# A change to a kernel

A Trainium2 kernel in raw Bass. Each change is traced through the code before it is run; then its result is given, and at the end why.

## The inputs

From the reference program:

~~~python
kernel_name = 'mk_seq_preln_d1_jaxref_r2_0b256b'
~~~

The reference program's inputs, by name, type and shape:

~~~text
L0_attn_x: float32 [8, 2048, 512]
L0_attn_A_log: float32 [512, 16]
L0_attn_D: float32 [512]
L0_attn_x_proj_w: float32 [96, 512]
L0_attn_dt_proj_w: float32 [512, 64]
L0_attn_dt_proj_b: float32 [512]
L0_ffn_weight_q: int8 [512, 512]
L0_ffn_weight_scale: float32 [512]
L0_ffn_bias: float32 [512]
~~~

## The kernel

This version passes the check below. Parts that the changes do not touch are left out, as marked.

~~~python
import concourse.bass as bass
from concourse import mybir
from contextlib import ExitStack
PERIOD = 1000
PLACES = {
        "act_b": (-254, -225, -223, -180, -180, -169, -139, -106, -105, -62, -29, 24, 33, 33, 72, 72, 108,
        108, 146, 157, 241, 241, 241, 241, 252, 361, 367, 382, 382, 385, 401, 518, 554, 554, 554, 555, 564,
        565, 582, 590, 675, 700),
        "add_b": (1370,),
        "add_c": (2141,),
        "aggr0": (-1134,),
        "amax": (1155,),
        "ascale": (1263,),
        "b_c": (-452,),
        "bc_out": (-478,),
        "bias_p": (20000, 20001, 20002, 20003),
        "carry": (32, 51, 110, 154, 208, 294, 329, 354, 528, 560, 594, 645, 663, 754, 829, 932),
        "centre": (1370, 1370, 1371, 1380),
        "d_t": (-442, -407, -375, -369),
        "decay": (-186, -185, -149, -113, -61, -58, -33, -7, -6, 30, 37, 37, 37, 37, 62, 62, 62, 109, 129,
        139, 142, 142, 142, 142, 180, 197, 197, 197, 222, 222, 222, 280, 280, 284, 299, 303, 347, 347, 414,
        470, 472, 509, 515, 515, 520, 530, 530, 537, 600, 633, 635, 635, 662, 662, 662, 662, 662, 662, 662,
# ... lines 23 to 79 left out
FIRST = {
# ... lines 81 to 152 left out
LAST = {
# ... lines 154 to 196 left out
def build(nc, cs, dg, b4, x, a_log, d_skip, wxp, wdt, dt_b, wq, ws, bias, out):
# ... lines 198 to 202 left out
    ALU = mybir.AluOpType
    ACT = mybir.ActivationFunctionType
    B, LB, D, NS = x.shape[0], 2048, 512, 16
    L = 512
    T = L // 128
    KB = D // 128
    NCH = B * LB // L
    CPB = LB // L
    END = NCH - 1
    MAGIC = 12582912.0
    NX = 4
    ROWS = {2: 4, 5: 4, 8: 4, 11: 4, 14: 4, 15: 2}
    DIAG = tuple(ROWS)
    SCALED = tuple(n for n in range(NS) if ROWS.get(n, 0) < T)
    BYACT = tuple((n, j) for n in SCALED for j in range(ROWS.get(n, 0), T))
    NPB = 3
    NXP = 1
    NXA = T - NXP
    NB, NDG = len(SCALED), len(DIAG)
    W = NDG * T * 128
    NA, ND, NG, NR = 7, 3, 2, 4
    xf = x.rearrange("b l d -> (b l) d")
    of = out.rearrange("b l d -> (b l) d")
    AX = mybir.AxisListType
    ctx = ExitStack()
    with ctx:
        def sb(name, shape, dt=fp32):
            return ctx.enter_context(nc.sbuf_tensor(name, shape, dt))
        def ps(name, shape, dt=fp32):
            return ctx.enter_context(nc.psum_tensor(name, shape, dt))
        def sem(name):
            return ctx.enter_context(nc.semaphore(name))
        X = [sb(f"X{i}", [128, T, D]) for i in range(NX)]
        XN = [sb(f"XN{i}", [128, T, D]) for i in range(2)]
        DEL = [sb(f"DEL{i}", [128, KB, L]) for i in range(2)]
        CB = sb("CB", [128, 4 * NG, L])
        XT = sb("XT", [128, KB, L])
        XP = sb("XP", [97, L])
        BC = [sb(f"BC{i}", [128, T, NS]) for i in range(2)]
        A = [sb(f"A{i}", [128, KB, L]) for i in range(NA)]
        DB = [sb(f"DB{i}", [128, T, D]) for i in range(ND)]
        DG = sb("DG", [128, NR, T, 128])
        CAR = sb("CAR", [128, NS, KB])
        C = sb("C", [128, T, D])
        QT = sb("QT", [128, T, KB, 128], bf16)
        ST = sb("ST", [128, T, 6])
        MV = sb("MV", [128, T, 2])
        SX = sb("SX", [128, 3, T])
        SM = sb("SM", [128, 4, T])
        PW = sb("PW", [128, 4, T])
        RO = sb("RO", [128, 4, T])
        AM = sb("AM", [128, 4, T])
        ones = sb("ones", [128, 128])
        eps = sb("eps", [128, 2])
        idf = sb("idf", [128, 128])
        wqb = sb("wqb", [128, KB, D], bf16)
        wxs = sb("wxs", [128, KB, 96])
        wds = sb("wds", [97, D])
        al = sb("al", [128, KB, NS])
        ae = sb("ae", [128, KB, NS])
        an = sb("an", [128, KB, NS])
        dd = sb("dd", [128, KB, 128])
        dks = sb("dks", [128, KB])
        wsb = sb("wsb", [128, D])
        bib = sb("bib", [128, D])
        one = sb("one", [1, 128], bf16)
        big = sb("big", [1, D], bf16)
        CQ = C[:, 0:T // 2, :].rearrange("p t d -> p (t d)").bitcast(int16)
        CT = C[:, T // 2:T, :].rearrange("p t d -> p (t d)").bitcast(int16).rearrange("p (b r) -> p b r", r=128)
        PB = [ps(f"PB{i}", [128, L]) for i in range(NPB)]
        Y = [ps(f"Y{i}", [128, D]) for i in range(T)]
        PM = ps("PM", [128, 512])
        s_w = sem("s_w")
        s_w2 = sem("s_w2")
        s_w3 = sem("s_w3")
        s_xl = [sem(f"s_xl{i}") for i in range(NX)]
        s_x0 = [sem(f"s_x0{j}") for j in range(T)]
        s_id = sem("s_id")
        s_one = sem("s_one")
        s_zero = sem("s_zero")
        s_zd = [sem(f"s_zd{i}") for i in range(2)]
        s_ae = sem("s_ae")
        s_an = sem("s_an")
        s_wb = sem("s_wb")
        s_db = sem("s_db")
        s_car = sem("s_car")
        s_mul = sem("s_mul")
        s_mg = sem("s_mg")
        s_cs = sem("s_cs")
        s_cb = [sem(f"s_cb{i}") for i in range(NG)]
        s_dgs = sem("s_dgs")
        s_dgl = [sem(f"s_dgl{i}") for i in range(NR)]
        s_dd = sem("s_dd")
        s_dy = sem("s_dy")
        s_y = sem("s_y")
        s_exp = sem("s_exp")
        s_tb = sem("s_tb")
        s_th = sem("s_th")
        s_scan = sem("s_scan")
        s_bn = sem("s_bn")
        s_ag = sem("s_ag")
        s_nm = sem("s_nm")
        s_sq = sem("s_sq")
        s_rs = sem("s_rs")
        s_sh = sem("s_sh")
        s_lv = sem("s_lv")
        s_st = sem("s_st")
        s_xn = sem("s_xn")
        s_xnp = sem("s_xnp")
        s_xt = sem("s_xt")
        s_xe = sem("s_xe")
        s_xd = sem("s_xd")
        s_xp = sem("s_xp")
        s_xpe = sem("s_xpe")
        s_bct = sem("s_bct")
        s_bce = sem("s_bce")
        s_dt = sem("s_dt")
        s_del = sem("s_del")
        s_dlt = sem("s_dlt")
        s_du = sem("s_du")
        s_c = sem("s_c")
        s_cl = sem("s_cl")
        s_am = sem("s_am")
        s_la = sem("s_la")
        s_ro = sem("s_ro")
        s_ir = sem("s_ir")
        s_qu = sem("s_qu")
        s_as = sem("s_as")
        s_k = sem("s_k")
        s_pv = sem("s_pv")
        s_z = sem("s_z")
        s_zm = sem("s_zm")
        s_ep = sem("s_ep")
        s_big = sem("s_big")
        s_qt = sem("s_qt")
        s_tr = sem("s_tr")
        s_qe = sem("s_qe")
        s_mm = sem("s_mm")
        s_o = sem("s_o")
        s_xb = sem("s_xb")
        s_fp = sem("s_fp")
        s_fv = sem("s_fv")
        s_end = sem("s_end")
        s_oa = sem("s_oa")
        s_op = sem("s_op")
        s_b4 = sem("s_b4")
        s_xo = [sem(f"s_xo{i}") for i in range(2)]
        s_ab = [sem(f"s_ab{i}") for i in range(2)]
        s_ac = [sem(f"s_ac{i}") for i in range(2)]
        block = ctx.enter_context(nc.Block())
        def bank(p, i):
            return PM if p else Y[i]
        def bank_q(p, j):
            return PM if p < END else Y[j]
        def place(name, i, p):
            if p == 0 and i < len(FIRST.get(name, ())):
                return FIRST[name][i]
            if p == END and name in LAST:
                return PERIOD * p + LAST[name][i]
            return PERIOD * p + PLACES[name][i]
        def run(**tasks):
            for _, name, i, p in sorted((place(name, i, p), name, i, p) for name in tasks
                                        for i in range(len(PLACES[name])) for p in range(NCH)):
                tasks[name](p, i)
        def car_done(s):
            full, k = divmod(s + 1, NS)
            return (full - full // CPB) * NS + (k if full % CPB != CPB - 1 else 0)
        def scaled(s):
            full, k = divmod(s + 1, NS)
            return full * NB + len([n for n in SCALED if n < k])
        def loaded(p):
            return 16 * (p // NX + (1 if p % NX else 0))
        def rows(p):
            return XN[(p + 1) % 2] if p == END else C
        def diag_unit(e):
            return NS * (e // NDG) + DIAG[e % NDG]
        def scaled_unit(m):
            return NS * (m // NB) + SCALED[m % NB]
        @block.sync
        def _(sp):
            def load(p):
                i = p % NX
                if p >= NX:
                    sp.wait_ge(s_xo[(p - NX) % 2], 16 * ((p - NX) // 2 + 1))
                    sp.wait_ge(s_c, T * (p - NX + 1))
                sp.dma_start(X[i][:, :, :], xf[p * L:(p + 1) * L, :].rearrange("(t p) d -> p t d", p=128))\
                  .then_inc(s_xl[i], 16)
            def later(p):
                if p >= 2:
                    load(p)
            def store_c(p):
                sp.wait_ge(s_xpe, p + 1)
                if p >= 2:
                    for q in range(4 * p - 4 - NG, 4 * p - 4):
                        sp.wait_ge(s_cb[q % NG], 16 * (q // NG + 1))
                sp.dma_start(cs[p % 2], XP[80:96, :]).then_inc(s_cs, 16)
            def load_c(p, q):
                sp.wait_ge(s_cs, 16 * (p + 1))
                i = 4 * p + q
                if i >= NG:
                    sp.wait_ge(s_mul, 4 * (i - NG) + 4)
                sp.dma_start(CB[:, 4 * (i % NG):4 * (i % NG) + 4, :],
                             cs[p % 2, 4 * q:4 * q + 4, :].partition_broadcast(128)).then_inc(s_cb[i % NG], 16)
            def store_g(p):
                sp.wait_ge(s_bce, p + 1)
                if p <= 1:
                    sp.wait_ge(s_zd[p], 16)
                if p >= 2:
                    for e in range(NDG * (p - 2), NDG * (p - 1)):
                        sp.wait_ge(s_dgl[e % NR], 16 * (e // NR + 1))
                diagonals = dg[p % 2, 0:128 * (W + 1)].rearrange("(p w) -> p w", w=W + 1)[:, 0:W]\
                    .rearrange("p (n j c) -> p n j c", n=NDG, c=128)
                for d, n in enumerate(DIAG):
                    sp.dma_start(diagonals[:, d, :, 0], BC[p % 2][:, :, n], allow_slow_non_contiguous=True)\
                      .then_inc(s_dgs, 16)
            def load_g(p, d):
                e = NDG * p + d
                sp.wait_ge(s_dgs, 16 * NDG * (p + 1))
                if e >= NR:
                    sp.wait_ge(s_tb, 4 * diag_unit(e - NR) + 4)
                elif e == NR - 1:
                    sp.wait_ge(s_zd[1], 16)
                sp.dma_start(DG[:, e % NR, :, :],
                             dg[p % 2, 0:128 * W].rearrange("(p n j c) -> p n j c", p=128, n=NDG, c=128)[:, d, :, :])\
                  .then_inc(s_dgl[e % NR], 16)
            def put_x(p):
                if p == END:
                    return
                sp.wait_ge(s_y, T * (p + 1))
                sp.dma_start(of[p * L:(p + 1) * L, :].rearrange("(t p) d -> p t d", p=128), X[p % NX][:, :, :])\
                  .then_inc(s_xo[p % 2], 16)
            def turn(p):
                if p == END:
                    return
                sp.wait_ge(s_c, T * (p + 1))
                sp.dma_start_transpose(CT, CQ).then_inc(s_tr, 16)
            def blank(i, r):
                sp.dma_start(dg[i, 0:128 * W].rearrange("(p n w) -> p n w", p=128, n=NDG),
                             DG[:, r, :, :].rearrange("p j c -> p (j c)").unsqueeze(1).broadcast_to([128, NDG, T * 128]))\
                  .then_inc(s_zd[i], 16)
# ... lines 443 to 452 left out
            def late(p, i):
                if p:
                    return
                if i == 1:
                    blank(1, NR - 1)
# ... lines 458 to 467 left out
            def put_last(p, j):
                if p == END:
                    sp.wait_ge(s_fp if j < 2 else s_fv, j % 2 + 1)
                    sp.dma_start(of[p * L + j * 128:p * L + (j + 1) * 128, :], rows(p)[:, j, :]).then_inc(s_end, 16)
            run(put_last=put_last, late=late, turn=lambda p, i: turn(p), load=lambda p, i: later(p), store_c=lambda p, i: store_c(p), load_c=load_c,
                store_g=lambda p, i: store_g(p), load_g=load_g, put_x=lambda p, i: put_x(p))
# ... lines 474 to 480 left out
        def _(gp):
# ... lines 482 to 493 left out
            gp.wait_ge(s_one, 1)
            gp.affine_select(out=idf[:, :], in_=ones[:, :], compare_op=ALU.is_equal, fill=0.0,
                             base=0, pattern=[[-1, 128]], channel_multiplier=1).then_inc(s_id, 1)
            def shift0(p):
                gp.wait_ge(s_rs, p + 1)
                if p >= 1:
                    gp.wait_ge(s_xn, NXA * p)
                gp.tensor_tensor(SM[:, 3, :], SM[:, 2, :], SM[:, 1, :], ALU.mult).then_inc(s_sh, 1)
            def xn_p(p, i):
                j = NXA + i
                if i == 0:
                    gp.wait_ge(s_sh, p + 1)
                    if p >= 2:
                        gp.wait_ge(s_tb, 4 * NS * (p - 1))
                gp.tensor_scalar(XN[p % 2][:, j, :], X[p % NX][:, j, :], SM[:, 2, j:j + 1], SM[:, 3, j:j + 1],
                                 ALU.mult, ALU.add).then_inc(s_xnp, 1)
                if p == 0 and i == NXP - 1:
                    skip()
            def skip():
                gp.wait_ge(s_ae, 1)
                gp.tensor_scalar(an[:, :, :], ae[:, :, :], -1.0, 1.0, ALU.mult, ALU.mult).then_inc(s_an, 1)
                gp.wait_ge(s_id, 1)
                gp.wait_ge(s_w, 80)
                for g in range(KB):
                    gp.tensor_scalar(dd[:, g, :], idf[:, :], dks[:, g:g + 1], 1.0, ALU.mult, ALU.mult).then_inc(s_dd, 1)
            def ascale(p):
                if p >= 1:
                    gp.wait_ge(s_st, p)
                gp.wait_ge(s_ir, p + 1)
                gp.tensor_tensor(PW[:, 3, :], PW[:, 1, :], RO[:, 3, :], ALU.mult).then_inc(s_qu, 1)
                gp.wait_ge(s_qu, p + 1)
                gp.tensor_tensor(RO[:, 1, :], PW[:, 3, :], RO[:, 2, :], ALU.add).then_inc(s_as, 1)
                gp.wait_ge(s_as, p + 1)
                gp.wait_ge(s_pv, p + 1)
                gp.tensor_tensor(AM[:, 0, :], RO[:, 0, :], RO[:, 1, :], ALU.mult).then_inc(s_z, 1)
                gp.wait_ge(s_z, p + 1)
                if p >= 1:
                    gp.wait_ge(s_oa, T * p)
                gp.tensor_scalar(AM[:, 1, :], AM[:, 0, :], 2e-6 * D, 1.0 / (254.0 * D), ALU.max, ALU.mult).then_inc(s_zm, 1)
            def step(p):
                if p == END:
                    gp.wait_ge(s_st, p)
                gp.wait_ge(s_k, p + 1)
                gp.tensor_tensor(AM[:, 3, :], AM[:, 2, :], RO[:, 0, :], ALU.mult).then_inc(s_st, 1)
            def times_c(k, n):
                s = NS * k + n
                if s == NS * NCH - 1:
                    gp.wait_ge(s_cb[s // 4 % NG], 16 * (s // 4 // NG + 1))
                    for g in range(KB):
                        gp.wait_ge(s_scan, 4 * s + g + 1)
                        gp.tensor_tensor(A[s % NA][:, g, :], A[s % NA][:, g, :], CB[:, s % (4 * NG), :],
                                         ALU.mult).then_inc(s_mg, 1)
                    return
                if k % CPB != CPB - 1:
                    gp.wait_ge(s_car, car_done(s))
                else:
                    gp.wait_ge(s_scan, 4 * (s + 1))
                gp.wait_ge(s_cb[s // 4 % NG], 16 * (s // 4 // NG + 1))
                gp.tensor_tensor(A[s % NA][:, :, :], A[s % NA][:, :, :],
                                 CB[:, s % (4 * NG), :].unsqueeze(1).broadcast_to([128, KB, L]), ALU.mult).then_inc(s_mul, 1)
            def centre(p, j):
                if p == END:
                    return
                if j == 0:
                    gp.wait_ge(s_st, p + 1)
                    gp.wait_ge(s_nm, p + 1)
                gp.tensor_scalar(CQ[:, j * D:(j + 1) * D], X[p % NX][:, j, :], SX[:, 1, j:j + 1], AM[:, 3, j:j + 1],
                                 ALU.add, ALU.mult).then_inc(s_c, 1)
            def scale_p(p):
                if p == END:
                    return
                gp.wait_ge(s_oa, T * (p + 1))
                gp.wait_ge(s_w3, 32)
                gp.tensor_tensor(C[:, :, :], C[:, :, :], wsb[:, :].unsqueeze(1).broadcast_to([128, T, D]), ALU.mult)\
                  .then_inc(s_op, 1)
            def add_b(p):
                if p == END:
                    return
                if p == 0:
                    gp.wait_ge(s_b4, 16)
                gp.wait_ge(s_xo[p % 2], 16 * (p // 2 + 1))
                gp.dma_start(of[p * L:(p + 1) * L, :].rearrange("(p t) d -> p (t d)", p=128),
                             b4.rearrange("t d -> (t d)").partition_broadcast(128), accum_op=ALU.add).then_inc(s_ab[p % 2], 16)
            def add_c(p):
                if p == END:
                    return
                gp.wait_ge(s_op, p + 1)
                gp.wait_ge(s_ab[p % 2], 16 * (p // 2 + 1))
                gp.dma_start(of[p * L:(p + 1) * L, :].rearrange("(t p) d -> p t d", p=128), C[:, :, :],
                             accum_op=ALU.add).then_inc(s_ac[p % 2], 16)
            def bias_p(p, j):
                if p == END:
                    gp.wait_ge(s_cl, T)
                    gp.wait_ge(s_w3, 32)
                    gp.tensor_tensor(X[p % NX][:, j, :], X[p % NX][:, j, :], bib[:, :], ALU.add).then_inc(s_xb, 1)
            def last_p(p, j):
                if p == END:
                    gp.wait_ge(s_o, j + 1)
                    gp.wait_ge(s_xb, j + 1)
                    gp.tensor_tensor(rows(p)[:, j, :], rows(p)[:, j, :], X[p % NX][:, j, :], ALU.add).then_inc(s_fp, 1)
            run(bias_p=bias_p, last_p=last_p, shift0=lambda p, i: shift0(p), xn_p=xn_p, ascale=lambda p, i: ascale(p), step=lambda p, i: step(p), centre=centre,
                times_c=times_c, scale_p=lambda p, i: scale_p(p), add_b=lambda p, i: add_b(p), add_c=lambda p, i: add_c(p))
        @block.scalar
        def _(act):
            act.preload_act_table_set("natural_log_exp_and_others")
            def decay(k, i):
                n, g = divmod(i, KB)
                s = NS * k + n
                if n == 0:
                    act.wait_ge(s_del, KB * k + g + 1)
                    if k == 0:
                        act.wait_ge(s_an, 1)
                if g == 0 and s >= NA:
                    act.wait_ge(s_th, 4 * (s - NA + 1))
                act.activation(A[s % NA][:, g, :], DEL[k % 2][:, g, :], ACT.Exp, scale=an[:, g, n:n + 1])\
                   .then_inc(s_exp, 1)
            def carry(k, n):
                s = NS * k + n
                if k % CPB != CPB - 1:
                    act.wait_ge(s_scan, 4 * (s + 1))
                    act.activation(CAR[:, n, :], A[s % NA][:, :, L - 1], ACT.Copy).then_inc(s_car, 1)
            def act_b(k, i):
                n, j = BYACT[i]
# ... lines 617 to 621 left out
                if j == ROWS.get(n, 0):
                    if m >= ND:
                        act.wait_ge(s_tb, 4 * scaled_unit(m - ND) + 4)
                i = act.activation(DB[m % ND][:, j, :], XN[k % 2][:, j, :], ACT.Copy, scale=BC[k % 2][:, j, n:n + 1])
                if j == T - 1:
                    i.then_inc(s_db, 1)
            def log0(p):
                act.wait_ge(s_ag, T * (p + 1))
                if p == 0:
                    act.wait_ge(s_one, 3)
                else:
                    act.wait_ge(s_sh, p)
                act.activation(SM[:, 0, :], MV[:, :, 1], ACT.Ln, bias=eps[:, 0:1]).then_inc(s_ep, 1)
                act.activation(SM[:, 1, :], MV[:, :, 0], ACT.Copy, scale=-1.0).then_inc(s_ep, 1)
            def rstd0(p):
                act.wait_ge(s_ep, 2 * p + 2)
                if p >= 1:
                    act.wait_ge(s_xn, NXA * p)
                    act.wait_ge(s_xnp, NXP * p)
                act.activation(SM[:, 2, :], SM[:, 0, :], ACT.Exp, scale=-0.5).then_inc(s_rs, 1)
            def square(p, j):
                act.wait_ge(s_y, T * p + j + 1)
                if j == 0:
                    act.wait_ge(s_wb, 2)
                    if p == END:
                        act.wait_ge(s_tb, 4 * NS * p)
                    elif p >= 1:
                        act.wait_ge(s_ac[(p - 1) % 2], 16 * ((p - 1) // 2 + 1))
                        act.wait_ge(s_pv, p)
                act.activation(rows(p)[:, j, :], X[p % NX][:, j, :], ACT.Square, bias=SX[:, 0, j:j + 1], scale=-float(D),
                               accum_out=SX[:, 2, j:j + 1]).then_inc(s_sq, 1)
            def var1(p):
                act.wait_ge(s_sq, T * (p + 1))
                if p >= 1:
                    act.wait_ge(s_c, T * p)
                    act.wait_ge(s_st, p)
                act.activation(PW[:, 0, :], SX[:, 2, :], ACT.Ln, bias=eps[:, 0:1], scale=1.0 / D ** 3).then_inc(s_lv, 1)
                act.activation(SX[:, 1, :], SX[:, 0, :], ACT.Copy, scale=-1.0 / D).then_inc(s_nm, 1)
                act.wait_ge(s_lv, p + 1)
                act.activation(RO[:, 0, :], PW[:, 0, :], ACT.Exp, scale=-0.5).then_inc(s_pv, 1)
            def root(p):
                act.wait_ge(s_am, p + (T if p == END else 1))
                if p >= 1:
                    act.wait_ge(s_as, p)
                act.activation(PW[:, 2, :], PW[:, 1, :], ACT.Ln, bias=eps[:, 1:2]).then_inc(s_la, 1)
                act.wait_ge(s_la, p + 1)
                act.activation(RO[:, 2, :], PW[:, 2, :], ACT.Exp, scale=0.5).then_inc(s_ro, 1)
            def xn(p, j):
                if j == 0:
                    act.wait_ge(s_sh, p + 1)
                    if p >= 2:
                        act.wait_ge(s_tb, 4 * NS * (p - 1))
                act.activation(XN[p % 2][:, j, :], X[p % NX][:, j, :], ACT.Identity, bias=SM[:, 3, j:j + 1],
                               scale=SM[:, 2, j:j + 1]).then_inc(s_xn, 1)
                if p == 0 and j == NXA - 1:
                    act.wait_ge(s_w, 80)
                    act.activation(ae[:, :, :], al[:, :, :], ACT.Exp).then_inc(s_ae, 1)
            def xt_out(p, g):
                n = KB * p + g
                if p > 0 or g % 2 == 0:
                    act.wait_ge(s_xt, n + 1)
                    if g == 0 and p >= 1:
                        act.wait_ge(s_dy, T * p)
                    act.activation(XT[:, g, :], bank(p, g)[:, :], ACT.Copy).then_inc(s_xe, 1)
                if p == 0 and g == KB - 1:
                    act.preload_act_table_set("softplus")
            def xp_out(p):
                act.wait_ge(s_xp, p + 1)
                if p >= 1:
                    act.wait_ge(s_dt, KB * p)
                    act.wait_ge(s_cs, 16 * p)
                act.activation(XP[0:96, :], PM[0:96, :], ACT.Copy).then_inc(s_xpe, 1)
            def bc_out(p):
                act.wait_ge(s_bct, p + 1)
                if p >= 2:
                    act.wait_ge(s_dgs, 16 * NDG * (p - 1))
                act.activation(BC[p % 2][:, :, :], PM[:, :].rearrange("p (t e) -> p t e", t=T)[:, :, 64:80],
                               ACT.Copy).then_inc(s_bce, 1)
            def delta(p, g):
                act.wait_ge(s_dt, KB * p + g + 1)
                if g == 0 and p >= 2:
                    act.wait_ge(s_exp, 4 * NS * (p - 1))
                    act.wait_ge(s_dlt, T * (p - 1))
                act.activation(DEL[p % 2][:, g, :], bank(p, g)[:, :], ACT.Softplus).then_inc(s_del, 1)
                if g == KB - 1:
                    act.preload_act_table_set("natural_log_exp_and_others")
            def scale_a(p, j):
                if p == END:
                    return
                act.wait_ge(s_mm, T * p + j + 1)
                act.wait_ge(s_k, p + 1)
                act.activation(C[:, j, :], bank_q(p, j)[:, :], ACT.Copy, scale=AM[:, 1, j:j + 1]).then_inc(s_oa, 1)
            def qt_out(p, j):
                if p == END:
                    act.wait_ge(s_qt, j + 1)
                    if j == 0:
                        act.wait_ge(s_mm, T * p)
                    act.activation(QT[:, j, :, :].rearrange("p k l -> p (k l)"), Y[j][:, :], ACT.Copy,
                                   bias=-MAGIC).then_inc(s_qe, 1)
                elif j == 0:
                    act.wait_ge(s_tr, 16 * (p + 1))
                    if p >= 1:
                        act.wait_ge(s_mm, T * p)
                    act.activation(QT[:, :, :, :].rearrange("p t k l -> p (t k l)"), CT.rearrange("p b r -> p (b r)"), ACT.Copy)\
                       .then_inc(s_qe, 1)
            run(xn=xn, square=square, log0=lambda p, i: log0(p), rstd0=lambda p, i: rstd0(p), var1=lambda p, i: var1(p), root=lambda p, i: root(p),
                xt_out=xt_out, delta=delta,
                xp_out=lambda p, i: xp_out(p), bc_out=lambda p, i: bc_out(p),
                qt_out=qt_out, scale_a=scale_a, decay=decay, act_b=act_b,
                carry=carry)
        @block.tensor
        def _(pe):
            pe.wait_ge(s_id, 1)
            for i in range(40):
                pe.transpose(PM[:, 0:128], idf[:, :], idf[:, :])
            def tb(k, i):
                n, g = divmod(i, KB)
                s = NS * k + n
                if g == 0:
                    if n in DIAG:
                        pe.wait_ge(s_du, T * (k + 1))
                        e = NDG * k + DIAG.index(n)
                        pe.wait_ge(s_dgl[e % NR], 16 * (e // NR + 1))
                    if n in SCALED:
                        pe.wait_ge(s_db, scaled(s))
                u = 4 * s + g
                if u >= NPB:
                    pe.wait_ge(s_scan, u - NPB + 1)
                for j in range(T):
                    if j < ROWS.get(n, 0):
                        i = pe.matmul(PB[u % NPB][:, j * 128:(j + 1) * 128], XN[k % 2][:, j, g * 128:(g + 1) * 128],
                                      DG[:, (NDG * k + DIAG.index(n)) % NR, j, :], start=True, stop=True)
                    else:
                        i = pe.transpose(PB[u % NPB][:, j * 128:(j + 1) * 128],
                                         DB[(scaled(s) - 1) % ND][:, j, g * 128:(g + 1) * 128], idf[:, :])
                i.then_inc(s_tb, 1)
            def th(k, i):
                n, j = divmod(i, T)
                s = NS * k + n
                if j == 0:
                    if s == NS * NCH - 1:
                        pe.wait_ge(s_mg, KB)
                    else:
                        pe.wait_ge(s_mul, s + 1)
                if n == 0:
                    if k >= 1:
                        pe.wait_ge(s_y, T * (k - 1) + j + 1)
                    else:
                        pe.wait_ge(s_dd, KB)
                    for g in range(KB):
                        i = pe.matmul(Y[j][:, g * 128:(g + 1) * 128], XT[:, g, j * 128:(j + 1) * 128], dd[:, g, :],
                                      start=(g == 0), stop=False, skip_group_check=True)
                    i.then_inc(s_dy, 1)
                for g in range(KB):
                    i = pe.matmul(Y[j][:, g * 128:(g + 1) * 128], A[s % NA][:, g, j * 128:(j + 1) * 128], idf[:, :],
                                  is_transpose=True, start=False, stop=(n == NS - 1), skip_group_check=True)
                i.then_inc(s_th, 1)
            def idle(p, i):
                if p == END:
                    if i == 0:
                        pe.wait_ge(s_y, T * NCH)
                        pe.wait_ge(s_oa, T * END)
                    elif i == 1:
                        pe.wait_ge(s_sq, T * NCH)
                    elif i == 2:
                        pe.wait_ge(s_as, NCH)
                    else:
                        pe.wait_ge(s_k, NCH)
                    for _ in range((16, 22, 12, 6)[i]):
                        pe.transpose(PM[:, 0:128], idf[:, :], idf[:, :])
            def warm(p, i):
                if p == 0:
                    if i == 0:
                        pe.wait_ge(s_bce, 1)
                    for _ in range(8):
                        pe.transpose(PM[:, 0:128], idf[:, :], idf[:, :])
            def x_t(p, g):
                if g == 0:
                    pe.wait_ge(s_xn, NXA * (p + 1))
                    pe.wait_ge(s_xnp, NXP * (p + 1))
                    if p >= 1:
                        pe.wait_ge(s_du, T * p)
                    if p >= 3:
                        pe.wait_ge(s_oa, T * (p - 2))
                elif p:
                    pe.wait_ge(s_xe, KB * p + g - 2)
                for j in range(T):
                    i = pe.transpose(bank(p, g)[:, j * 128:(j + 1) * 128], XN[p % 2][:, j, g * 128:(g + 1) * 128],
                                     idf[:, :])
                i.then_inc(s_xt, 1)
            def x_p(p, g):
                if p == 0:
                    pe.wait_ge(s_xd if g % 2 else s_xe, g // 2 + 1)
                    pe.wait_ge(s_w, 80)
                elif g == 0:
                    pe.wait_ge(s_xe, KB * (p + 1) - 2)
                i = pe.matmul(PM[0:96, :], wxs[:, g, :], XT[:, g, :], start=(g == 0), stop=(g == KB - 1))
                if g == KB - 1:
                    i.then_inc(s_xp, 1)
            def b_c(p):
                pe.wait_ge(s_xpe, p + 1)
                for j in range(T):
                    i = pe.transpose(PM[:, j * 128:j * 128 + 96], XP[0:96, j * 128:(j + 1) * 128], idf[0:96, 0:96])
                i.then_inc(s_bct, 1)
            def d_t(p, g):
                if g == 0:
                    if p == 0:
                        pe.wait_ge(s_xpe, 1)
                        pe.wait_ge(s_one, 5)
                    else:
                        pe.wait_ge(s_bce, p + 1)
                elif p:
                    pe.wait_ge(s_del, KB * p + g)
                pe.matmul(bank(p, g)[:, :], wds[:, g * 128:(g + 1) * 128], XP[:, :], start=True, stop=True)\
                  .then_inc(s_dt, 1)
            def dl_t(p, j):
                if j == 0:
                    pe.wait_ge(s_del, KB * (p + 1))
                elif p:
                    pe.wait_ge(s_du, T * p + j)
                for g in range(KB):
                    i = pe.transpose(bank(p, j)[:, g * 128:(g + 1) * 128], DEL[p % 2][:, g, j * 128:(j + 1) * 128],
                                     idf[:, :])
                i.then_inc(s_dlt, 1)
            def q_t(p, j):
                if p < END:
                    return
                pe.wait_ge(s_cl, j + 1)
                if j == 0:
                    pe.wait_ge(s_big, 2)
                    pe.wait_ge(s_du, T * NCH)
                    pe.wait_ge(s_oa, T * p)
                pe.matmul(Y[j][:, :], one[:, :], big[:, :], start=True, stop=False, skip_group_check=True)
                for g in range(KB):
                    i = pe.matmul(Y[j][:, g * 128:(g + 1) * 128], rows(p)[:, j, g * 128:(g + 1) * 128], idf[:, :],
                                  is_transpose=True, start=False, stop=(g == KB - 1), skip_group_check=True)
                i.then_inc(s_qt, 1)
            def q_mm(p, j):
                n = T * p + j
                if p == END:
                    pe.wait_ge(s_qe, p + j + 1)
                elif j == 0:
                    pe.wait_ge(s_qe, p + 1)
                    pe.wait_ge(s_du, T * min(p + 3, NCH))
                    if p >= 1:
                        pe.wait_ge(s_oa, T * p)
                else:
                    pe.wait_ge(s_oa, n)
                if n == 0:
                    pe.wait_ge(s_wb, 2)
                for g in range(KB):
                    i = pe.matmul(bank_q(p, j)[:, :], QT[:, j, g, :], wqb[:, g, :], start=(g == 0), stop=(g == KB - 1))
                i.then_inc(s_mm, 1)
            run(idle=idle, warm=warm, x_t=x_t, x_p=x_p, d_t=d_t, b_c=lambda p, i: b_c(p), dl_t=dl_t, q_t=q_t, q_mm=q_mm, tb=tb, th=th)
        @block.vector
        def _(dve):
            def weights(p, h):
                if p:
                    return
                dve.wait_ge(s_w2, 16 * (h + 1))
                low = C[:, :, :].rearrange("p t d -> p (t d)").bitcast(int32)\
                    .rearrange("p (k o two) -> p k o two", k=2, two=2)[:, :, :, 0]
                dve.tensor_copy(wqb[:, 2 * h:2 * h + 2, :], low).then_inc(s_wb, 1)
            def xt_d(p, i):
                if p == 0:
                    g = 2 * i + 1
                    dve.wait_ge(s_xt, g + 1)
                    dve.tensor_copy(XT[:, g, :], bank(p, g)[:, :]).then_inc(s_xd, 1)
            def scan(k, i):
                n, g = divmod(i, KB)
                s = NS * k + n
                dve.wait_ge(s_exp, 4 * s + g + 1)
                dve.wait_ge(s_tb, 4 * s + g + 1)
                init = 0.0
                if k % CPB:
                    if g == 0:
                        dve.wait_ge(s_car, car_done(s - NS))
                    init = CAR[:, n, g:g + 1]
                dve.tensor_tensor_scan(A[s % NA][:, g, :], A[s % NA][:, g, :], PB[(4 * s + g) % NPB][:, :], init,
                                       ALU.mult, ALU.add).then_inc(s_scan, 1)
            def gather(p, j):
                dve.wait_ge(s_th, 4 * NS * (p + 1) - 3 + j)
                if j == 0 and p >= 1:
                    dve.wait_ge(s_sq, T * p)
                    dve.wait_ge(s_nm, p)
                dve.scalar_tensor_tensor(X[p % NX][:, j, :], Y[j][:, :], 1.0, X[p % NX][:, j, :], ALU.mult, ALU.add,
                                         accum_out=SX[:, 0, j:j + 1]).then_inc(s_y, 1)
            def stats(p, j):
                n = T * p + j
                if p == 0:
                    dve.wait_ge(s_x0[j], 16)
                elif j == 0:
                    dve.wait_ge(s_xl[p % NX], loaded(p))
                    dve.wait_ge(s_ag, T * p)
                dve.bn_stats(ST[:, j, :], X[p % NX][:, j, :]).then_inc(s_bn, 1)
            def aggr(p):
                dve.wait_ge(s_bn, T * (p + 1))
                if p >= 1:
                    dve.wait_ge(s_ep, 2 * p)
                for i in range(T):
                    dve.bn_aggr(MV[:, i, :], ST[:, i, :]).then_inc(s_ag, 1)
            def du(p, j):
                n = T * p + j
                dve.wait_ge(s_dlt, n + 1)
                dve.tensor_tensor(XN[p % 2][:, j, :], bank(p, j)[:, :], XN[p % 2][:, j, :], ALU.mult).then_inc(s_du, 1)
            def amax(p):
                if p >= 1:
                    dve.wait_ge(s_as, p)
                if p == END:
                    for j in range(T):
                        dve.wait_ge(s_sq, T * p + j + 1)
                        dve.tensor_reduce(PW[:, 1, j:j + 1], rows(p)[:, j, :], AX.X, ALU.max).then_inc(s_am, 1)
                else:
                    dve.wait_ge(s_sq, T * (p + 1))
                    dve.tensor_reduce(PW[:, 1, :], C[:, :, :], AX.X, ALU.max).then_inc(s_am, 1)
            def inv(p):
                dve.wait_ge(s_ro, p + 1)
                if p >= 1:
                    dve.wait_ge(s_qu, p)
                dve.reciprocal(RO[:, 3, :], RO[:, 2, :]).then_inc(s_ir, 1)
            def scales(p):
                dve.wait_ge(s_zm, p + 1)
                if p >= 1:
                    dve.wait_ge(s_st, p)
                dve.reciprocal(AM[:, 2, :], AM[:, 1, :]).then_inc(s_k, 1)
            def last_q(p, j):
                if p == END:
                    dve.wait_ge(s_st, p + 1)
                    dve.wait_ge(s_nm, p + 1)
                    dve.tensor_scalar(rows(p)[:, j, :], X[p % NX][:, j, :], SX[:, 1, j:j + 1], AM[:, 3, j:j + 1],
                                      ALU.add, ALU.mult).then_inc(s_cl, 1)
            def scale_out(p, j):
                n = T * p + j
                if p < END:
                    return
                dve.wait_ge(s_mm, n + 1)
                dve.scalar_tensor_tensor(rows(p)[:, j, :], bank_q(p, j)[:, :], AM[:, 1, j:j + 1], wsb[:, :],
                                         ALU.mult, ALU.mult).then_inc(s_o, 1)
            def last_v(p, i):
                j = i + 2
                if p == END:
                    dve.wait_ge(s_o, j + 1)
                    dve.wait_ge(s_xb, j + 1)
                    dve.tensor_tensor(rows(p)[:, j, :], rows(p)[:, j, :], X[p % NX][:, j, :], ALU.add).then_inc(s_fv, 1)
            run(last_v=last_v, xt_d=xt_d, stats0=stats, aggr0=lambda p, i: aggr(p), gather=gather, du=du, amax=lambda p, i: amax(p),
                scale_out=scale_out, inv=lambda p, i: inv(p), scales=lambda p, i: scales(p),
                weights=weights, last_q=last_q, scan=scan)
_INS = ["x", "a_log", "d_skip", "wxp", "wdt", "dt_b", "wq", "ws", "bias"]
def kernel(L0_attn_x, L0_attn_A_log, L0_attn_D, L0_attn_x_proj_w, L0_attn_dt_proj_w, L0_attn_dt_proj_b,
           L0_ffn_weight_q, L0_ffn_weight_scale, L0_ffn_bias):
    import numpy as _np
    import concourse.bacc as _bacc
    from concourse import mybir as _mybir
    from concourse.bass_utils import run_bass_kernel_spmd as _run
    nc = _bacc.Bacc("TRN2", target_bir_lowering=False, num_devices=1)
    host = [L0_attn_x, L0_attn_A_log, _np.asarray(L0_attn_D).reshape(4, 128).T, _np.asarray(L0_attn_x_proj_w).T, _np.asarray(L0_attn_dt_proj_w).T,
            _np.asarray(L0_attn_dt_proj_b).reshape(1, 512), _np.asarray(L0_ffn_weight_q).T, L0_ffn_weight_scale, L0_ffn_bias]
    arrays, args = {}, []
    for name, a in zip(_INS, host):
        a = _np.ascontiguousarray(a)
        if a.dtype.kind in "iu":
            a = a.astype(_np.int64)
        arrays[f"in_{name}"] = a
        args.append(nc.dram_tensor(f"in_{name}", a.shape, _mybir.dt.from_np(a.dtype), kind="ExternalInput").ap())
    o = nc.dram_tensor("out_0", (8, 2048, 512), _mybir.dt.float32, kind="ExternalOutput").ap()
    cs = nc.dram_tensor("c_rows", (2, 16, 512), _mybir.dt.float32).ap()
    dg = nc.dram_tensor("b_diag", (2, 128 * 3073), _mybir.dt.float32).ap()
    b4 = nc.dram_tensor("bias_rows", (4, 512), _mybir.dt.float32).ap()
    build(nc, cs, dg, b4, *args, o)
    r = _run(nc, [arrays], core_ids=[0])
    return r.results[0]["out_0"]
~~~

## The check

Each version is built for the chip and then run in the instruction-level simulator with its race detector on. The run must end, and the outputs must be finite and agree with the reference within bounds. A version can fail by a data race, a semaphore race, a deadlock, NaN or inf, wrong values, a read of memory that it has not written, or a refusal by the build. The simulator fills memory that was never written with NaN and refuses most reads of bytes that still belong to an earlier tile.

## Change 1, to the kernel above

~~~diff
--- before.py
+++ after.py
@@ -270,7 +270,8 @@
         CQ = C[:, 0:T // 2, :].rearrange("p t d -> p (t d)").bitcast(int16)
         CT = C[:, T // 2:T, :].rearrange("p t d -> p (t d)").bitcast(int16).rearrange("p (b r) -> p b r", r=128)
         PB = [ps(f"PB{i}", [128, L]) for i in range(NPB)]
-        Y = [ps(f"Y{i}", [128, D]) for i in range(T)]
+        YR = ps("YR", [128, 2, T // 2, D])
+        Y = [YR[:, i // 2, i % 2, :] for i in range(T)]
         PM = ps("PM", [128, 512])
         s_w = sem("s_w")
         s_w2 = sem("s_w2")
@@ -350,6 +351,8 @@
         s_ab = [sem(f"s_ab{i}") for i in range(2)]
         s_ac = [sem(f"s_ac{i}") for i in range(2)]
         block = ctx.enter_context(nc.Block())
+        def chan(rows, g):
+            return rows.rearrange("p (m g) -> p m g", g=KB)[:, :, g]
         def bank(p, i):
             return PM if p else Y[i]
         def bank_q(p, j):
@@ -749,15 +752,18 @@
                     pe.wait_ge(s_scan, u - NPB + 1)
                 for j in range(T):
                     if j < ROWS.get(n, 0):
-                        i = pe.matmul(PB[u % NPB][:, j * 128:(j + 1) * 128], XN[k % 2][:, j, g * 128:(g + 1) * 128],
+                        i = pe.matmul(PB[u % NPB][:, j * 128:(j + 1) * 128], chan(XN[k % 2][:, j, :], g),
                                       DG[:, (NDG * k + DIAG.index(n)) % NR, j, :], start=True, stop=True)
                     else:
                         i = pe.transpose(PB[u % NPB][:, j * 128:(j + 1) * 128],
-                                         DB[(scaled(s) - 1) % ND][:, j, g * 128:(g + 1) * 128], idf[:, :])
+                                         chan(DB[(scaled(s) - 1) % ND][:, j, :], g), idf[:, :])
                 i.then_inc(s_tb, 1)
             def th(k, i):
                 n, j = divmod(i, T)
                 s = NS * k + n
+                at = [[chan(YR[:, r, j // 2, (j % 2) * 256:(j % 2) * 256 + 256], g) for r in range(2)]
+                      for g in range(KB)]
+                half = [slice(64 * r, 64 * r + 64) for r in range(2)]
                 if j == 0:
                     if s == NS * NCH - 1:
                         pe.wait_ge(s_mg, KB)
@@ -765,16 +771,18 @@
                         pe.wait_ge(s_mul, s + 1)
                 if n == 0:
                     if k >= 1:
-                        pe.wait_ge(s_y, T * (k - 1) + j + 1)
+                        pe.wait_ge(s_y, T * (k - 1) + 2 * (j // 2) + 2)
                     else:
                         pe.wait_ge(s_dd, KB)
                     for g in range(KB):
-                        i = pe.matmul(Y[j][:, g * 128:(g + 1) * 128], XT[:, g, j * 128:(j + 1) * 128], dd[:, g, :],
-                                      start=(g == 0), stop=False, skip_group_check=True)
+                        for r in range(2):
+                            i = pe.matmul(at[g][r], XT[half[r], g, j * 128:(j + 1) * 128], dd[half[r], g, half[r]],
+                                          start=(g == 0 and j % 2 == 0), stop=False, skip_group_check=True)
                     i.then_inc(s_dy, 1)
                 for g in range(KB):
-                    i = pe.matmul(Y[j][:, g * 128:(g + 1) * 128], A[s % NA][:, g, j * 128:(j + 1) * 128], idf[:, :],
-                                  is_transpose=True, start=False, stop=(n == NS - 1), skip_group_check=True)
+                    for r in range(2):
+                        i = pe.matmul(at[g][r], A[s % NA][half[r], g, j * 128:(j + 1) * 128], idf[half[r], half[r]],
+                                      is_transpose=True, start=False, stop=(n == NS - 1), skip_group_check=True)
                 i.then_inc(s_th, 1)
             def idle(p, i):
                 if p == END:
@@ -806,7 +814,7 @@
                 elif p:
                     pe.wait_ge(s_xe, KB * p + g - 2)
                 for j in range(T):
-                    i = pe.transpose(bank(p, g)[:, j * 128:(j + 1) * 128], XN[p % 2][:, j, g * 128:(g + 1) * 128],
+                    i = pe.transpose(bank(p, g)[:, j * 128:(j + 1) * 128], chan(XN[p % 2][:, j, :], g),
                                      idf[:, :])
                 i.then_inc(s_xt, 1)
             def x_p(p, g):
@@ -840,7 +848,7 @@
                 elif p:
                     pe.wait_ge(s_du, T * p + j)
                 for g in range(KB):
-                    i = pe.transpose(bank(p, j)[:, g * 128:(g + 1) * 128], DEL[p % 2][:, g, j * 128:(j + 1) * 128],
+                    i = pe.transpose(chan(bank(p, j)[:, :], g), DEL[p % 2][:, g, j * 128:(j + 1) * 128],
                                      idf[:, :])
                 i.then_inc(s_dlt, 1)
             def q_t(p, j):
@@ -904,7 +912,9 @@
                 if j == 0 and p >= 1:
                     dve.wait_ge(s_sq, T * p)
                     dve.wait_ge(s_nm, p)
-                dve.scalar_tensor_tensor(X[p % NX][:, j, :], Y[j][:, :], 1.0, X[p % NX][:, j, :], ALU.mult, ALU.add,
+                rows_x = X[p % NX][:, j, :].rearrange("p (r c) -> p r c", r=2)
+                sums = YR[:, :, j // 2, (j % 2) * 256:(j % 2) * 256 + 256]
+                dve.scalar_tensor_tensor(rows_x, sums, 1.0, rows_x, ALU.mult, ALU.add,
                                          accum_out=SX[:, 0, j:j + 1]).then_inc(s_y, 1)
             def stats(p, j):
                 n = T * p + j
@@ -974,8 +984,10 @@
     from concourse import mybir as _mybir
     from concourse.bass_utils import run_bass_kernel_spmd as _run
     nc = _bacc.Bacc("TRN2", target_bir_lowering=False, num_devices=1)
-    host = [L0_attn_x, L0_attn_A_log, _np.asarray(L0_attn_D).reshape(4, 128).T, _np.asarray(L0_attn_x_proj_w).T, _np.asarray(L0_attn_dt_proj_w).T,
-            _np.asarray(L0_attn_dt_proj_b).reshape(1, 512), _np.asarray(L0_ffn_weight_q).T, L0_ffn_weight_scale, L0_ffn_bias]
+    order = _np.arange(512).reshape(128, 4).T.reshape(512)
+    host = [L0_attn_x, _np.asarray(L0_attn_A_log)[order], _np.asarray(L0_attn_D)[order].reshape(4, 128).T,
+            _np.asarray(L0_attn_x_proj_w).T[order], _np.asarray(L0_attn_dt_proj_w).T[:, order],
+            _np.asarray(L0_attn_dt_proj_b)[order].reshape(1, 512), _np.asarray(L0_ffn_weight_q).T, L0_ffn_weight_scale, L0_ffn_bias]
     arrays, args = {}, []
     for name, a in zip(_INS, host):
         a = _np.ascontiguousarray(a)
~~~

### Trace

1. The hunks, in order.
- `YR = ps("YR", [128, 2, T // 2, D])` replaces four tensors; `Y[i]` becomes `YR[:, i // 2, i % 2, :]`. PSUM shape and names.
- `chan(rows, g)` selects columns g, g+4, g+8 and so on.
- `tb`: the stationary operands from `XN` and `DB` become `chan` views.
- `th`: new outputs `at[g][r]`, partition halves `half[r]`, a new `s_y` threshold, two matmuls for each old one, a new `start` rule.
- `x_t`: the transpose input becomes `chan(XN...)`.
- `dl_t`: the transpose output becomes `chan(bank(p, j)[:, :], g)`.
- `gather`: reads `sums` from `YR`, with `X` viewed as `[128, 2, 256]`; its `s_th` threshold is unchanged.
- Host: `order` permutes `a_log`, `d_skip`, `wxp`, `wdt`, `dt_b`.

2. PSUM space. `YR` holds 2 × 2 × 512 fp32, 8 KiB per partition, four banks. With three `PB` banks and `PM` the total stays eight. Index `[r, b]` is bank 2r + b, so `Y[i]` is bank i.

3. Channel order. `order[g*128 + m] = 4m + g`. `chan(.., g)[m]` is column 4m + g. So partition m of `XT[:, g, :]` holds channel 4m + g, matching the permuted `wxp` rows, `wdt` columns, `dks[m, g]` and `a_log` rows, provided the unprinted loads split 512 as g × 128 + m. `dl_t` writes `DEL[:, g]` to columns 4m + g, natural order, which `du` multiplies with `XN` in natural order. The permutation is consistent.

4. Output layout of `th`. `at[g][r]` is bank 2r + j//2, columns (j%2)·256 + 4m' + g for m' in 0..63. The operand partition is m = 64r + m', channel 256r + 4m' + g. `gather` pairs `rows_x[p, r, c]`, channel 256r + c, with `sums[p, r, c]`. With c = 4m' + g these agree. Row tile j = 0 and j = 1 share banks 0 and 2; j = 2 and j = 3 share banks 1 and 3.

5. Operand legality. Both operands of each half matmul start at partition 0 or 64, output [128, 64] fp32 from partition 0. The two row tiles r = 0 and r = 1 write banks j//2 and 2 + j//2, never the same bank, so the row-tile collision is avoided. The strided outputs are fp32, so the pairing rule for narrow transposes does not apply. `gather` has one PSUM input. Whether the builder takes a step-4 transpose output or a 64-row `is_transpose` matmul is not decided by the printed lines.

6. Written-bits. At n = 0, j = 0, g = 0 has `start=True` for r = 0 and r = 1, clearing banks 0 and 2. The Trainium skill, "PSUM — Partial Sum Buffer", states that a start clears the bits of the whole bank, that a matmul without start overwrites where the bit is clear, and that a strided output sets bits only on its own columns. So g = 1..3 and all of j = 1 overwrite first and then accumulate. This needs `th` index 0 issued before 1, and 2 before 3; those places are left out, though the `s_th` counting in `gather` needs index order.

7. Does the next chunk overwrite sums still unread? The new wait is `T*(k-1) + 2*(j//2) + 2`. For k = 1: j = 0 and 1 need `s_y >= 2`, gathers 0 and 1 of chunk 0; j = 2 and 3 need 4. For k = 31 (NCH = 32): 122 and 124. Both readers of a bank pair are done before its bits are cleared. This direction is closed.

8. Can the stronger wait deadlock? `gather(0, 1)` needs `s_th >= 62`, from `th(0, 61)`. `s_th` counts in issue order, so all of chunk 0 precedes `th(1, 0)` on the PE. If vector work placed between `gather(0, 0)` and `gather(0, 1)` needed PE work behind `th(1, 0)`, a cycle would form, for example a `scan` needing a `tb`. The places are left out, so this stays possible but unproven.

9. Does `gather` read a bank the PE may still write? The line is `dve.wait_ge(s_th, 4 * NS * (p + 1) - 3 + j)`. For p = 0: j = 0 waits 61, which is `th(0, 60)`, n = 15, j = 0. Before the change that bank was `Y[0]` alone, and `th(0, 61)` wrote `Y[1]`. Now `gather(0, 0)` reads banks 0 and 2, columns 0..255, while `th(0, 61)` (n = 15, j = 1) writes banks 0 and 2, columns 256..511, on all 128 partitions.

10. Does anything order those two? `th(0, 61)` has j = 1, n = 15, so it executes no wait of its own: the `j == 0` and `n == 0` branches are both skipped. `gather(0, 0)` waits only on 61. The PE cannot have waited on `s_y >= 1` ahead of `th(0, 61)` through `th` itself, since those waits belong to chunk 1. On the vector side, a value of 62 would have to be known before `gather(0, 0)`; a `scan` waiting on `s_tb` from a `tb` placed after `th(0, 61)` could carry that, and the places are left out. On the printed lines no wait ties the two. The same page of the Trainium skill states that two engines on one bank and quadrant collide even at disjoint columns, and that guarding must be by bank, not by address.

11. Other trips. `gather(0, 2)` waits 63 and reads banks 1 and 3 while `th(0, 63)` writes them: the same conflict. `gather(0, 1)` at 62 and `gather(0, 3)` at 64 follow the last writer of their banks and are clean. For p = 15, j = 0 the wait is 1021 against writer 1022. For p = 31 it is 2045 against 2046; no `tb` remains that late, because `th(31, 60)` already needs `s_mg >= 4` after the final scans, so no scan can carry the missing order there. The short count recurs 64 times.

12. Chunk 0 use of `Y` through `bank(0, i)`. `x_t`, `d_t` and `dl_t` still use whole bank i, read by `xt_out`, `xt_d`, `delta` and `du`. `th(0, 0)` now touches banks 0 and 2 rather than 0. It waits on `s_mul >= 1`, which follows scans that follow `tb`; `tb` for a diagonal state waits `s_du >= 4`, and state 0 waits `s_db` from `act_b`, whose waits are partly left out. The vector engine's `du` increments are needed for every product, so the printed design points to all four being done, but the deciding line is unseen.

13. The last chunk. `q_t(END, j)` writes `Y[j]`, now read by two gathers each. It waits `s_cl >= j + 1`; `last_q` waits `s_st >= 32`, which chains through `s_k`, `s_zm`, `s_pv` and `s_sq >= T * 32`, and `square` waits `s_y` for each j. All four gathers finish before the first `q_t` write, so the reuse is ordered.

14. Weighing. Layout, bits, space and the next-chunk wait hold. The unchanged `s_th` threshold in `gather` leaves a vector read of banks 0 and 2 unordered with the PE write of `th(0, 61)`, and likewise banks 1 and 3 with `th(0, 63)`. A build refusal of the new matmul forms would come earlier but rests on unknown builder behaviour; the deadlock of step 8 is only possible. The values would be right if the detector compared bytes alone, which leaves some room for a pass. The forecast is a PSUM bank conflict reported as a data race, probably at `gather(0, 0)`.

Verdict before the run: it fails with a data race (chance of passing: 22 in 100).

### Result

The version failed with a data race.

~~~text
PsumBankConflict: PSUM bank conflict (core 0): DVE READ(YR) and the earlier PE WRITE(YR) both use PSUM bank 3, partitions 0-31, and nothing orders them: the earlier instruction is PE instruction #1063 and engine DVE is only synchronized with PE instructions through #1056.
Prior Instruction I-13402 :  PE Matmult out=[dt.float32@YR_set+259:[[2048, 128], [4, 64]]] in=[dt.float32@idf_set:[[128, 64], [1, 64]], dt.float32@A1_set+1664:[[2048, 64], [1, 128]]] start_tensor_calc=False stop_tensor_calc=True is_transpose=True tile_size=(64, 128) tile_position=(0, 0) 
Current Instruction I-44383 : DVE TensorScalarPtr wait:S[s_th]>=61 out=[dt.float32@X0_set:[[2048, 128], [1, 512]], dt.float32@SX_set:[[12, 128], [1, 1]]] in=[dt.float32@YR_set:[[2048, 128], [1024, 2], [1, 256]], 1, dt.float32@X0_set:[[2048, 128], [1, 512]]] op0=AluOpType.mult reverse0=False op1=AluOpType.add reverse1=False apply_transpose=False is_tensor_scalar_addr=False is_scalar_tensor_tensor=True is_tensor_tensor_scan=False negate_second_output=False  update:S[s_y]++1
~~~

## Trying a fix

Steps 9 to 11 found it. Bank 3 is `YR` bank 0 behind three `PB` banks; `YR_set+259` is j = 1, g = 3, r = 0 of `th(0, 61)`, instruction #1063, while `s_th>=61` covers only #1056. Both gathers of a bank pair need its last writer's count.

~~~diff
--- before.py
+++ after.py
@@ -909,5 +909,5 @@
                                        ALU.mult, ALU.add).then_inc(s_scan, 1)
             def gather(p, j):
-                dve.wait_ge(s_th, 4 * NS * (p + 1) - 3 + j)
+                dve.wait_ge(s_th, 4 * NS * (p + 1) - 2 + 2 * (j // 2))
                 if j == 0 and p >= 1:
                     dve.wait_ge(s_sq, T * p)
~~~

For chunk 0 the thresholds become 62, 62, 64, 64, so each gather follows both writers of its banks; the `s_y` waits already guard the next chunk. The new risk is a deadlock: `gather(0, 0)` now holds the vector queue for `th(0, 61)`, and a `tb` placed before it may need a later scan. The places are unseen, but three `PB` banks give some slack. Chunk 0's reuse of whole `Y` banks is a smaller risk. Chance of passing: 70 in 100.

The patched version passed the check.

The run confirms that the waits 62, 62, 64, 64 close the conflict, and that neither the feared deadlock nor the chunk 0 reuse fails in the simulator; the patched version was not run on a chip. The patch cures the fault. It puts gathers 0 and 2 after the second `th` of their bank pair, with which they may not overlap once the banks are shared. The slack ascribed to three `PB` banks rested on left-out places.

## Why change 1 failed

The Trainium skill, "PSUM — Partial Sum Buffer", states that two engines on one bank and quadrant collide even at disjoint columns, so on a chip the run could end with an error and a wrong read when the two overlap in time. Before the change each `Y[j]` owned a bank, and the count `4 * NS * (p + 1) - 3 + j` reached that bank's last writer.

The trace in hindsight. The forecast was right. Steps 9 and 10 decided it, and they hold: the wait for 61 leaves `th(0, 61)` unordered.

Settled in the simulator: step 5's doubt, since the build took the 64-row and strided matmuls; step 10's doubt, since no `scan` carried the order; step 14's byte-only detector, since it compares banks. The deadlock of step 8 did not occur in the patched version, which keeps that `s_y` wait and waits longer in `gather`. Steps 3, 6, 8, 10 and 12 rested on left-out lines.

To carry over. When a change makes several tiles share a PSUM bank, recount the waits so that each read by another engine is ordered, one way or the other, against every PE write to that bank in the same 32-partition quadrants, not merely to its own columns. Here the reader's wait needed the same update as the writer's reuse wait.
